# A change to a kernel

A Trainium2 kernel in raw Bass. Each change is traced through the code before it is run; then its result is given, and at the end why.

## The inputs

From the reference program:

~~~python
kernel_name = 'mk_metaformer_d1_conv_nhwc256_r2_0e5ce5'
~~~

The reference program's inputs, by name, type and shape:

~~~text
x: float32 [1, 192, 192, 128]
L0_conv_l_pair: float32 [1, 192, 192, 128]
L0_conv_protein_pair: float32 [1, 192, 192, 128]
L0_conv_inter_pair: float32 [1, 192, 192, 128]
L0_conv_z_mask: float32 [1, 192, 192]
L0_conv_ln_g: float32 [128]
L0_conv_ln_b: float32 [128]
L0_conv_lnc_g: float32 [64]
L0_conv_lnc_b: float32 [64]
L0_conv_Wg1: float32 [128, 64]
L0_conv_bg1: float32 [64]
L0_conv_Wg2: float32 [128, 64]
L0_conv_bg2: float32 [64]
L0_conv_Wg3: float32 [128, 64]
L0_conv_bg3: float32 [64]
L0_conv_W1: float32 [128, 64]
L0_conv_b1: float32 [64]
L0_conv_W2: float32 [128, 64]
L0_conv_b2: float32 [64]
L0_conv_W3: float32 [128, 64]
L0_conv_b3: float32 [64]
L0_conv_Wend: float32 [128, 128]
L0_conv_bend: float32 [128]
L0_conv_Wsum: float32 [64, 128]
L0_conv_bsum: float32 [128]
L0_ffn_Wr: float32 [128, 8]
L0_ffn_br: float32 [8]
L0_ffn_W1: float32 [8, 128, 256]
L0_ffn_b1: float32 [8, 256]
L0_ffn_W2: float32 [8, 256, 128]
L0_ffn_b2: float32 [8, 128]
L0_ffn_gamma: float32 [128]
L0_ffn_beta: float32 [128]
~~~

## The kernel

This version passes the check below. Parts that the changes do not touch are left out, as marked.

~~~python
from contextlib import ExitStack
import concourse.bass as bass
from concourse import mybir
F32 = mybir.dt.float32
F32R = mybir.dt.float32r
I32 = mybir.dt.int32
ALU = mybir.AluOpType
ACT = mybir.ActivationFunctionType
AX = mybir.AxisListType
P = 128
N = 192
CH = 128
# ... lines 13 to 15 left out
NBLK = N // BLOCK_A
# ... lines 17 to 22 left out
TOKENS = N * N
EXPERTS = 8
FF = 256
NCHUNK = 2 * FF // P
CAPACITY = -(-TOKENS * 5 // (4 * EXPERTS))
# ... lines 28 to 30 left out
CHUNKS = ((0, 8), (8, 16), (16, 24))
# ... lines 32 to 36 left out
class Chain:
    def __init__(self, eng, sem):
        self.eng, self.sem, self.count = eng, sem, 0
    def link(self, ins):
        self.count += 1
        ins.then_inc(self.sem, 1)
        self.eng.wait_ge(self.sem, self.count)
def load_tiles(eng, dst, src, n, sem, tiles=(0, TPB)):
# ... lines 45 to 69 left out
def ln_step(nc, dve, step, stepped, before, stats, work, channels, mulv, addv, rstd, shift, plus=0.0):
    v = nc.vector
    mean2, m2, diff, sq, var, t = (work[:, k, :] for k in range(6))
# ... lines 73 to 76 left out
        ins = v.tensor_tensor(work[:, 0:2, :].rearrange("p k w -> p w k"), stats[:, :, 1:3], stats[:, :, 4:6], ALU.add)
    elif step == 1:
        ins = v.tensor_tensor(diff, stats[:, :, 1], stats[:, :, 4], ALU.subtract)
    elif step == 2:
        ins = v.scalar_tensor_tensor(sq, diff, 0.25 * mulv, diff, ALU.mult, ALU.mult)
    elif step == 3:
        ins = v.scalar_tensor_tensor(var, m2, mulv / channels, sq, ALU.mult, ALU.add)
    elif step == 4:
        ins = v.tensor_scalar(var, var, addv, None, ALU.add)
    elif step < 5 + RSQRT_STEPS:
        ins = rsqrt_step(v, step - 5, y, t, var)
    else:
        ins = v.scalar_tensor_tensor(shift, mean2, -0.5, y, ALU.mult, ALU.mult)
# ... lines 90 to 97 left out
    mean2, m2, diff, sq, var, t = (part(work[:, q]) for q in range(6))
# ... lines 99 to 103 left out
        ins = v.tensor_tensor(work[:, 0:2, lo:hi, :].rearrange("p q k w -> p (k w) q"), of[:, :, 1:3], of[:, :, 4:6], ALU.add)
    elif step == 1:
        ins = v.tensor_tensor(diff, of[:, :, 1], of[:, :, 4], ALU.subtract)
    elif step == 2:
        ins = v.scalar_tensor_tensor(sq, diff, 0.25, diff, ALU.mult, ALU.mult)
# ... lines 109 to 112 left out
        ins = v.tensor_scalar(var, var, EPS5, None, ALU.add)
    elif step < 5 + RSQRT_STEPS:
        ins = rsqrt_step(v, step - 5, y, t, var)
    else:
        ins = v.scalar_tensor_tensor(shift, mean2, -0.5, y, ALU.mult, ALU.mult)
    ins.then_inc(stepped, 1)
def setup_parts(nc, d, s, ctx, ps):
    sb = lambda name, shape, dt=F32: ctx.enter_context(nc.sbuf_tensor(name, shape, dt))
    sem = lambda name: ctx.enter_context(nc.semaphore(name))
# ... lines 122 to 131 left out
    loaded, ident_made, const_made = sem("setup_loaded"), sem("ident_made"), sem("const_made")
    folds_made, folded, zm_turned, own = sem("folds_made"), sem("folded"), sem("zm_turned"), sem("setup_own")
# ... lines 134 to 145 left out
        half = slice(HID * h, HID * h + HID)
        more_loads += [(lnc_g[half, :], col(d["lnc_g"])), (lnc_b[half, :], col(d["lnc_b"])), (ws_raw[half, :], d["Wsum"])]
    n_loads = len(loads)
    def sync(sp):
        for dst, src in loads[0::2]:
            sp.dma_start(dst, src).then_inc(loaded, 16)
    def scalar(act):
        for dst, src in loads[1::2]:
            act.dma_start(dst, src).then_inc(loaded, 16)
    def gpsimd(pool):
        for dst, src in more_loads:
            pool.dma_start(dst, src).then_inc(more_loaded, 16)
        nc.gpsimd.memset(s["ident"][:], 0.0).then_inc(ident_made, 1)
        pool.wait_ge(ident_made, 1)
        nc.gpsimd.affine_select(out=s["ident"][:], in_=s["ident"][:], compare_op=ALU.not_equal, fill=1.0,
                                base=0, pattern=[[-1, P]], channel_multiplier=1).then_inc(ident_made, 1)
        nc.gpsimd.memset(s["ones"][:], 1.0).then_inc(const_made, 1)
        nc.gpsimd.memset(zeros[:], 0.0).then_inc(const_made, 1)
        nc.gpsimd.memset(s["ws2"][:], 0.0).then_inc(const_made, 1)
    def vector_first(dve):
        dve.wait_ge(const_made, 3)
        dve.wait_ge(loaded, 16 * n_loads)
        dve.wait_ge(more_loaded, 16 * len(more_loads))
        chain = Chain(dve, own)
        v = nc.vector
        chain.link(v.tensor_tensor(ln_b[:], ln_b[:], ln_g[:], ALU.subtract))
        chain.link(v.tensor_tensor(lnc_b[:], lnc_b[:], lnc_g[:], ALU.subtract))
        v.tensor_scalar(fold[:], zeros[:], ln_b[:, 0:1], 1.0 / CH, ALU.add, ALU.mult).then_inc(folds_made, 1)
        v.tensor_scalar(foldc[:], zeros[0:HID, :], lnc_b[0:HID, 0:1], 1.0 / HID, ALU.add, ALU.mult).then_inc(folds_made, 1)
        chain.link(v.tensor_scalar(bias_row[:, 0:512], bias_row[:, 0:512], 1.0 / CH, None, ALU.mult))
        v.tensor_scalar(bias_row[:, 512:640], bias_row[:, 512:640], 1.0 / HID, None, ALU.mult).then_inc(folds_made, 1)
# ... lines 177 to 196 left out
        ident = s["ident"]
        for bank, cols in ((2, slice(0, P)), (3, slice(P, N)), (4, slice(64, N))):
# ... lines 199 to 203 left out
        nc.tensor.matmul(ps[:, 0, :], s["ones"][0:1, :], bias_row[:, 0:512], start=False, stop=True).then_inc(folded, 1)
        nc.tensor.matmul(ps[:, 1, 0:CH], foldc[:], ws_raw[0:HID, :], start=True, stop=False)
        nc.tensor.matmul(ps[:, 1, 0:CH], s["ones"][0:1, :], bias_row[:, 512:640], start=False, stop=True).then_inc(folded, 1)
# ... lines 207 to 245 left out
def chain_step(nc, dve, step, stepped, before, stats, work, parts, rstd, shift, ready):
    v = nc.vector
    tiles = stats.shape[1]
    mean2, m2, diff, sq, var, t = (work[:, q, 0:tiles] for q in range(6))
# ... lines 250 to 253 left out
        ins = v.tensor_tensor(work[:, 0:2, 0:tiles].rearrange("p q w -> p w q"), stats[:, :, 1:3], stats[:, :, 4:6], ALU.add)
    elif step == 1:
        ins = v.tensor_tensor(diff, stats[:, :, 1], stats[:, :, 4], ALU.subtract)
    elif step == 2:
        ins = v.scalar_tensor_tensor(sq, diff, 0.25, diff, ALU.mult, ALU.mult)
    elif step == 3:
        ins = v.scalar_tensor_tensor(var, m2, 1.0 / CH, sq, ALU.mult, ALU.add)
# ... lines 261 to 264 left out
        ins = rsqrt_step(v, step - 5, y, t, var)
    elif step == LN_STEPS - 1:
        ins = v.scalar_tensor_tensor(shift, mean2, -0.5, y, ALU.mult, ALU.mult)
# ... lines 268 to 292 left out
def project_phase(nc, d, s):
    with ExitStack() as ctx:
        sb = lambda name, shape, dt=F32: ctx.enter_context(nc.sbuf_tensor(name, shape, dt))
        sem = lambda name: ctx.enter_context(nc.semaphore(name))
# ... lines 297 to 311 left out
        loaded = [[sem(f"loaded_{name}_{k}") for k in range(len(CHUNKS))] for name, _, _ in PASSES]
        statted = [sem("statted_early"), sem("statted_late")]
        coefs_ready, own, pool_passed = [sem("early_ready"), sem("late_ready")], sem("coef_stepped_a"), sem("pool_passed_a")
        q_made = sem("q_made")
        normed_act, normed_pool = sem("normed_act"), sem("normed_pool")
        turned, copied, projected = sem("turned"), sem("copied"), sem("projected")
# ... lines 318 to 322 left out
        block = ctx.enter_context(nc.Block())
# ... lines 324 to 340 left out
        def _(sp):
# ... lines 342 to 397 left out
        def norm(wait, engine_op, sem_out, n, G, which, last):
            if ahead(G, 3, last) is None:
                return
            count, (i, g, t0, size) = ahead(G, 3, last)
            if g == 0 or (i == 3 and t0 == IP_SPLIT):
                chain = chain_of(i, t0)[0]
                wait(coefs_ready[chain], n + count // NG_A + 1 + (chain == LATE and i == 3))
            for t in which(i, t0, size):
                ins = engine_op(tiles_in[i][:, t, :], coef_at(i, 0, t), coef_at(i, 1, t))
            ins.then_inc(sem_out, 1)
        @block.scalar
        def _(act):
            def op(x, r, b):
                return nc.scalar.activation(x, x, ACT.Identity, bias=b, scale=r)
            def copy_turned(n, count, grp):
                i, g, t0, size = grp
                act.wait_ge(turned, NG_A * n + count + 1)
                need(act, projected, NG_A * n + count - 1)
                if i == 0:
                    for k, (lo, _) in enumerate(CHUNKS):
                        if t0 == lo:
                            need(act, stored_xT[k], 16 * (n + count // NG_A))
                nc.scalar.copy(turned_x(count, i, t0, size), psT[:, count % 2, 0:size * P]).then_inc(copied, 1)
# ... lines 421 to 441 left out
        def _(pool):
# ... lines 443 to 474 left out
        def _(pe):
# ... lines 476 to 479 left out
            def turn(n, count, grp):
                i, g, t0, size = grp
                pe.wait_ge(normed_act, NG_A * n + count + 1)
                pe.wait_ge(normed_pool, NG_A * n + count + 1)
                need(pe, copied, NG_A * n + count - 1)
                for j in range(size):
                    ins = nc.tensor.transpose(psT[:, count % 2, j * P:j * P + P], tiles_in[i][:, t0 + j, :], s["ident"][:])
                ins.then_inc(turned, 1)
# ... lines 488 to 502 left out
        def _(dve):
            v = nc.vector
            chains = 0
            def stats_of(n, i, t):
# ... lines 507 to 509 left out
                chain, at = chain_of(i, t)
# ... lines 511 to 527 left out
            def body(n, last):
                for G, (i, g, t0, size) in enumerate(GROUPS_A):
# ... lines 530 to 533 left out
                    for k in range(max(len(coefs), len(tiles))):
                        if k < len(coefs):
                            chain, ahead_by, step = coefs[k]
# ... lines 537 to 576 left out
def mix_buffers(s):
    shared = s["shared"]
    X = 2 * TPB * CH
# ... lines 580 to 584 left out
def ffn_inputs(s):
    shared = s["shared"]
    X, H, B = 2 * TPB * CH, 8 * CH, TPB * CH
    return (shared[:, X + H:X + H + B].rearrange("p (t c) -> p t c", t=TPB),
            shared[:, X:X + H].rearrange("p (r t c) -> p r t c", r=2, t=4))
def triangle_phase(nc, d, s):
    with ExitStack() as ctx:
        sb = lambda name, shape, dt=F32: ctx.enter_context(nc.sbuf_tensor(name, shape, dt))
        sem = lambda name: ctx.enter_context(nc.semaphore(name))
# ... lines 594 to 604 left out
        loaded = s["operands_loaded"]
        turned, copied, summed, taken = sem("turned_b"), sem("copied_b"), sem("summed_b"), sem("taken_b")
        packed_act, packed_pool, packed_dve = sem("packed_act"), sem("packed_pool"), sem("packed_dve")
        block = ctx.enter_context(nc.Block())
# ... lines 609 to 621 left out
        def _(sp):
# ... lines 623 to 636 left out
        def _(pe):
            ident = s["ident"]
            def turn(Q):
                g, par, q = place(Q)
                if q == 0:
                    pe.wait_ge(loaded[par], 16 * N_LOADS * (g // 2 + 2 - par))
                need(pe, copied, Q - 1)
                wide, high = psT[:, Q % 2, 0, 0:2 * N], psT[:, Q % 2, 1, 0:2 * N]
                ends = lambda ap: ap.rearrange("p (e j) -> p e j", e=2)[:, :, P:N]
                for half, a in ((wide, 0), (high, P)):
                    for e in range(2):
                        nc.tensor.transpose(half[:, N * e:N * e + P], row(par, "ab1_low", a, 2 * q + e), ident[:])
                    ins = nc.tensor.transpose(ends(half), row(par, "ab1_high", a, 2 * q), ident[:])
                ins.then_inc(turned, 1)
# ... lines 651 to 672 left out
        def _(act):
            for Q in range(PAIRS_B):
                may_pack(act, Q)
                nc.scalar.copy(pp_now[:, Q % 2], pair_of(pp_low, Q)).then_inc(packed_act, 1)
                act.wait_ge(turned, Q + 1)
                nc.scalar.copy(ab1T[:, Q % 2].rearrange("p e j -> p (e j)"), psT[:, Q % 2, 0, 0:2 * N])
                nc.scalar.copy(sta_now[0:64, Q % 2].rearrange("p e j -> p (e j)"), psT[0:64, Q % 2, 1, 0:2 * N]).then_inc(copied, 1)
        @block.gpsimd
        def _(pool):
            for Q in range(PAIRS_B):
                may_pack(pool, Q)
                nc.gpsimd.tensor_copy(lp_now[:, Q % 2], pair_of(lp_low, Q))
                nc.gpsimd.tensor_copy(mov_now[:, Q % 2], pair_of(mov_high, Q)).then_inc(packed_pool, 1)
        @block.vector
        def _(dve):
# ... lines 688 to 692 left out
            def add(tiles, part):
# ... lines 694 to 702 left out
PAIRS = TPB // 2
CHUNK_OF = [k for k, (lo, hi) in enumerate(CHUNKS) for _ in range(lo, hi)]
def mix_phase(nc, d, s):
    with ExitStack() as ctx:
        sb = lambda name, shape, dt=F32: ctx.enter_context(nc.sbuf_tensor(name, shape, dt))
        sem = lambda name: ctx.enter_context(nc.semaphore(name))
# ... lines 709 to 711 left out
        coef_t, coef_2 = coefs[:, :, :, TRI_KIND, :], coefs[:, :, :, X2_KIND, :]
# ... lines 713 to 723 left out
        tri_normed_pool, turned, copied, projected, gated, tri_projected = (
# ... lines 725 to 729 left out
        y_made, x2_made, routed = sem("y_made"), sem("x2_made"), s["routed"]
        block = ctx.enter_context(nc.Block())
# ... lines 732 to 749 left out
        def to_measure(m, par, j):
            if isinstance(m, int) and (m, par) == (0, 0):
                block = (0, 1) if j < PAIRS // 2 else (1, 0)
# ... lines 753 to 755 left out
        def _(sp):
# ... lines 757 to 769 left out
            for par in range(2):
                for k in range(len(CHUNKS)):
                    sp.wait_ge(stored[par][k], 16 * NBLK // 2)
        def norm_tri(wait, op, sem_out, m, par, j, which):
# ... lines 774 to 776 left out
            if not isinstance(m, int) or PAIRS * n + j > 3:
                wait(turned, PAIRS * n + j - 3)
# ... lines 779 to 781 left out
        def _(act):
            def op(out, x, r, b):
                return nc.scalar.activation(out, x, ACT.Identity, bias=b, scale=r)
            def copy_turned(m, par, j):
                c = PAIRS * (2 * m + par) + j
                act.wait_ge(turned, c + 1)
                need(act, tri_projected, c - 1)
                nc.scalar.copy(triT[:, j % 2, :], psT[:, j % 2, 0:P]).then_inc(copied, 1)
# ... lines 790 to 805 left out
        def _(pool):
# ... lines 807 to 810 left out
            def slot(m, par, j):
# ... lines 812 to 816 left out
                pool.wait_ge(y_made, PAIRS * n + j + 1)
# ... lines 818 to 820 left out
                if not isinstance(m, int) or m > 0:
                    pool.wait_ge(routed, PAIRS * (n - 2) + j + 1)
                nc.gpsimd.tensor_tensor(x2[:, par, 2 * j:2 * j + 2, :], y[:, j % 2], x_in[:, par, 2 * j:2 * j + 2, :],
                                        ALU.add).then_inc(x2_made, 1)
# ... lines 825 to 828 left out
        def _(pe):
            w_end = s["w_all"][:, 6 * HID:6 * HID + CH]
            def turn(m, par, j):
                c = PAIRS * (2 * m + par) + j
                need(pe, copied, c - 1)
                pe.wait_ge(tri_normed_act, c + 1)
                pe.wait_ge(tri_normed_pool, c + 1)
                nc.tensor.transpose(psT[:, j % 2, 0:P], tri_n[:, j % 4].rearrange("p t c -> p (t c)"), s["ident"][:]
                                    ).then_inc(turned, 1)
            def slot(m, par, j):
# ... lines 839 to 860 left out
                if there(rm, rpar):
                    if pair == 0:
                        pe.wait_ge(coefs2_ready, 2 * rm + rpar + 1)
                    if pair % 2 == 1:
# ... lines 865 to 867 left out
                            ins = nc.tensor.matmul(s["psR"][32 * k:32 * k + 1, 0:CH], coef_2[:, rpar, 0, t:t + 1], x2[:, rpar, t, :],
                                                   start=False, stop=ends)
                        ins.then_inc(routed, 2)
            nc.tensor.matmul(s["psR"][:, 0:CH], s["ones"][0:HID, :], s["ws2"][0:HID, CH:2 * CH], start=True, stop=False)
# ... lines 872 to 874 left out
        def _(dve):
# ... lines 876 to 883 left out
            def coef_step(m, par, step):
# ... lines 885 to 896 left out
                elif step == LN_STEPS:
                    dve.wait_ge(stepped, before + LN_STEPS)
                    if tri_there:
                        v.tensor_scalar(now[:, 1, TRI_KIND, :], now[:, 1, TRI_KIND, :], 1.0, None, ALU.add).then_inc(shifted_t, 1)
                    if x2_there:
                        v.tensor_copy(s["coef_2"][:, :, bass.ds(TPB * (n - 2), TPB)], coef_2[:, par]).then_inc(coefs2_ready, 1)
# ... lines 903 to 906 left out
            def stats_x2(m, par, j):
                n = 2 * m + par
                dve.wait_ge(x2_made, PAIRS * n + j + 1)
# ... lines 910 to 940 left out
def load_x2(eng, d, s, n, k):
    lo, hi = CHUNKS[k]
    eng.dma_start(s["x2"][:, lo:hi, :].rearrange("p t c -> p (t c)"),
                  d["s_x2"][bass.ds(n, 1), :, lo * CH:hi * CH].rearrange("o p c -> (o p) c")).then_inc(s["x2_loaded"][k], 16)
def norm_x2(nc, s, n, g, i):
    t = 4 * g + i
    r, b = (s["coef_2"][:, q, bass.ds(TPB * n + t, 1)] for q in range(2))
# ... lines 948 to 1094 stand in the diff
            for lo, hi in (((0, 6),) if n < NBLK - 2 else ((0, 3), (3, 6)) if n < NBLK - 1 else ((0, 4), (4, 6)))]
CHAIN_D = {G: c for c, (first, end) in enumerate(CHAINS_D) for G in range(first, end)}
CHAIN_SPLIT = 7
STEPS_D = {}
for _c, (_first, _end) in enumerate(CHAINS_D):
    for _step in range(LN_STEPS):
        STEPS_D.setdefault(_end + 1 + (_step >= CHAIN_SPLIT and _end < SLOTS_D), []).append((_c, _step))
# ... lines 1102 to 1114 left out
U_RING = 4
def ffn_phase(nc, d, s):
    with ExitStack() as ctx:
        sb = lambda name, shape, dt=F32: ctx.enter_context(nc.sbuf_tensor(name, shape, dt))
        sem = lambda name: ctx.enter_context(nc.semaphore(name))
        G4 = 4 * CH
        x2 = s["x2"]
        x2b, vv, o_buf = sb("x2_beta", [P, 2, TPB, CH]), sb("ffn_sum", [P, 2, TPB, CH]), sb("out_buf", [P, TPB, CH])
        xh, xb, u = s["xh_d"], sb("xh_b2", [P, 3, 4, CH]), sb("u_d", [P, U_RING, 4, CH])
        xT_high, xT_low = sb("xT_high", [P, 2, G4], F32R), sb("xT_low", [P, 2, G4], F32R)
        hT = sb("hT", [P, 2, NCHUNK, G4])
# ... lines 1126 to 1132 stand in the diff
        xb_made, x2b_made, v_made, u_made, u_made_dve, u_made_pool, scaled, final = (
            sem(k) for k in ("xb_made", "x2b_made", "v_made", "u_made", "u_made_dve", "u_made_pool", "scaled", "final"))
        split = sem("split_d")
        statted, stepped = sem("statted_d"), sem("coef_stepped_d")
        block = ctx.enter_context(nc.Block())
# ... lines 1138 to 1143 left out
        def _(sp):
            def store(G):
                n, par, g = place(G)
                k = g // 2
                lo, hi = CHUNKS[k]
                sp.wait_ge(final, G + 1)
                if hi <= LOW:
                    sp.dma_start(d["out"][bass.ds(BLOCK_A * n + lo, hi - lo), 0:P, :].rearrange("a b c -> b a c"),
                                 o_buf[:, lo:hi, :]).then_inc(stored[k], 16)
                else:
# ... lines 1154 to 1159 stand in the diff
                    sp.wait_ge(x2b_made, S + 1)
                    load_x2(sp, d, s, S // NG + 1, S % NG // 2)
                for G in SCALED_IN.get(S - 1, []):
                    if G % 2 == 1:
                        store(G)
            for k in range(len(CHUNKS)):
                sp.wait_ge(stored[k], 16 * CHUNK_DMAS[k] * NBLK)
        def chain_done(eng, G):
            eng.wait_ge(stepped, LN_STEPS * (CHAIN_D[G] + 1))
# ... lines 1169 to 1174 left out
        @block.scalar
        def _(act):
            def op(out, x, r, b):
                return nc.scalar.activation(out, x, ACT.Identity, bias=b, scale=r)
            def copy_turned(G):
# ... lines 1180 to 1186 stand in the diff
                        act.wait_ge(raised, NCHUNK * S + f + 1)
# ... lines 1188 to 1194 stand in the diff
                    need(act, final, G - U_RING + 1)
                    scale_op(op, G, range(2) if G in HALVED_D else range(4), u_made)
        @block.tensor
        def _(pe):
            def turn(G):
                pe.wait_ge(normed, G + 1)
                need(pe, split, G - 1)
                for i in range(4):
                    ins = nc.tensor.transpose(psT[:, G % 2, i * P:i * P + P], xh[:, G % 2, i, :], s["ident"][:])
                ins.then_inc(turned, 1)
            def lower(G):
                pe.wait_ge(gelued, NCHUNK * (G + 1))
# ... lines 1207 to 1227 stand in the diff
        @block.gpsimd
        def _(pool):
            def op(out, x, r, b):
                return nc.gpsimd.tensor_scalar(out, x, r, b, ALU.mult, ALU.add)
            def spread(row):
                return row.unsqueeze(1).broadcast_to([P, 4, CH])
            def times_gamma(G):
# ... lines 1235 to 1242 left out
                nc.gpsimd.tensor_tensor(u[:, G % U_RING], u[:, G % U_RING], spread(s["gamma"][:]), ALU.mult).then_inc(scaled, 1)
            def add_rows(G):
# ... lines 1245 to 1247 left out
                need(pool, v_made, G - 2)
                nc.gpsimd.tensor_tensor(xb[:, G % 3], xh[:, G % 2], spread(s["b2"][:]), ALU.add).then_inc(xb_made, 1)
                if 4 * g == CHUNKS[k][0]:
                    pool.wait_ge(loaded[k], 16 * (n + 1))
# ... lines 1252 to 1257 stand in the diff
                    times_gamma(G)
                if S + 1 < SLOTS_D:
                    add_rows(S + 1)
        @block.vector
        def _(dve):
            v = nc.vector
            def norm(G, i):
                n, par, g = place(G)
                if i == 0:
                    k = CHUNK_OF[4 * g]
                    if 4 * g == CHUNKS[k][0]:
                        dve.wait_ge(loaded[k], 16 * (n + 1))
                    need(dve, turned, G - 1)
                    need(dve, xb_made, G - 1)
                norm_x2(nc, s, n, g, i)
            def split_low(G):
                dve.wait_ge(copied, G + 1)
                need(dve, raised, NCHUNK * (G - 1))
                v.tensor_tensor(xT_low[:, G % 2, :], psT[:, G % 2, :], xT_high[:, G % 2, :].bitcast(F32), ALU.subtract
                                ).then_inc(split, 1)
# ... lines 1278 to 1293 left out
                        coef[:, par, 0, tiles], coef[:, par, 1, tiles])
            def add_residual(G):
                n, par, g = place(G)
# ... lines 1297 to 1303 stand in the diff
                need(dve, final, G - U_RING + 1)
                scale_op(lambda out, x, r, b: v.tensor_scalar(out, x, r, b, ALU.mult, ALU.add), G, range(2, 4), u_made_dve)
            def finish(G):
                n, par, g = place(G)
                k = CHUNK_OF[4 * g]
                dve.wait_ge(scaled, G + 1)
                if 4 * g == CHUNKS[k][0]:
# ... lines 1311 to 1317 stand in the diff
                    if 2 <= S < SLOTS_D + 2:
                        stats_of(S - 2, i)
                for i in range(4):
                    if S + 2 < SLOTS_D:
# ... lines 1322 to 1328 stand in the diff
                        scale_late(G)
                for link in STEPS_D.get(S, []):
                    coef_step(*link)
                if S < SLOTS_D:
# ... lines 1333 to 1339 left out
def metaformer_kernel(nc, x, l_pair, protein_pair, inter_pair, z_mask, ln_g, ln_b, lnc_g, lnc_b, Wg1, bg1, Wg2, bg2,
                      Wg3, bg3, W1, b1, W2, b2, W3, b3, Wend, bend, Wsum, bsum, Wr, br, W1e, b1e, W2e, b2e, gamma, beta, out):
    grid = lambda ap: ap.rearrange("o a b c -> (o a) b c")
    d = dict(x=grid(x), lp=grid(l_pair), pp=grid(protein_pair), ip=grid(inter_pair), zm=z_mask.rearrange("o a b -> (o a) b"),
             ln_g=ln_g, ln_b=ln_b, lnc_g=lnc_g, lnc_b=lnc_b, Wg1=Wg1, bg1=bg1, Wg2=Wg2, bg2=bg2, Wg3=Wg3, bg3=bg3,
             W1=W1, b1=b1, W2=W2, b2=b2, W3=W3, b3=b3, Wend=Wend, bend=bend, Wsum=Wsum, bsum=bsum,
             Wr=Wr, br=br, W1e=W1e, b1e=b1e, W2e=W2e, b2e=b2e, gamma=gamma, beta=beta, out=grid(out))
# ... lines 1347 to 1352 left out
    with ExitStack() as ctx:
        s = {}
        for name, shape in (("ident", [P, P]), ("ones", [P, P]), ("w_all", [P, 6 * HID + CH]), ("ws2", [P, 2 * CH]),
                            ("mask", [P, NBLK * TPB]), ("coef_2", [P, 2, NBLK * TPB]),
                            ("w1", [P, 2 * FF]), ("w2", [P, NCHUNK, CH]), ("b1", [P, NCHUNK]), ("b2", [P, CH]),
                            ("gamma", [P, CH]), ("beta", [P, CH])):
# ... lines 1359 to 1361 left out
        s["x2_loaded"] = [ctx.enter_context(nc.semaphore(f"loaded_d_{k}")) for k in range(len(CHUNKS))]
        s["normed_d"], s["routed"] = (ctx.enter_context(nc.semaphore(k)) for k in ("normed_d", "routed"))
        chunk_sems = lambda name: [ctx.enter_context(nc.semaphore(f"{name}_{k}")) for k in range(len(CHUNKS))]
        s["loaded_x"] = [chunk_sems(f"loaded_xc{par}") for par in range(2)]
        s["loaded_xT"] = [chunk_sems(f"loaded_xT{par}") for par in range(2)]
        s["operands_loaded"] = [ctx.enter_context(nc.semaphore(f"loaded_{k}")) for k in ("even", "odd")]
        s["shared"] = ctx.enter_context(nc.sbuf_tensor("shared", [P, SPARE + len(PASSES) * TPB * CH], F32))
        s["operands"] = operand_views(s["shared"])
        s["x2"], s["xh_d"] = ffn_inputs(s)
        with nc.sbuf_tensor("tri", [P, NBLK * TPB, HID], F32) as tri:
# ... lines 1372 to 1381 stand in the diff
_FFN = ['Wr', 'br', 'W1', 'b1', 'W2', 'b2', 'gamma', 'beta']
_INS = ['x'] + ['L0_conv_' + n for n in _CONV] + ['L0_ffn_' + n for n in _FFN]
def kernel(**inputs):
# ... lines 1385 to 1398 left out
~~~

## The check

Each version is built for the chip and then run in the instruction-level simulator with its race detector on. The run must end, and the outputs must be finite and agree with the reference within bounds. A version can fail by a data race, a semaphore race, a deadlock, NaN or inf, wrong values, a read of memory that it has not written, or a refusal by the build. The simulator fills memory that was never written with NaN and refuses most reads of bytes that still belong to an earlier tile.

## Change 1, to the kernel above

~~~diff
--- before.py
+++ after.py
@@ -948,147 +948,168 @@
     ins = nc.vector.tensor_scalar(s["xh_d"][:, g % 2, i, :], s["x2"][:, t, :], r, b, ALU.mult, ALU.add)
     if i == 3:
         ins.then_inc(s["normed_d"], 1)
-def route_phase(nc, d, s):
-    with ExitStack() as ctx:
-        sb = lambda name, shape, dt=F32: ctx.enter_context(nc.sbuf_tensor(name, shape, dt))
-        sem = lambda name: ctx.enter_context(nc.semaphore(name))
-        E = EXPERTS
-        wr, br = sb("wr", [CH, E]), sb("br", [1, E])
-        shift_sum = sb("shift_sum", [P, 1])
-        mean, mean_col = sb("mean_rows", [P, CH]), sb("mean_col", [CH, 1])
-        vec = sb("router_rows", [1, 12, E])
-        scal = sb("router_scalars", [1, 16])
-        sq = sb("router_squares", [1, 3, E, E])
-        pick = sb("router_picks", [1, 2, E])
-        pick_v = sb("router_pick_v", [1, 2, E])
-        chosen, w_pair = sb("chosen", [1, 2], I32), sb("w_pair", [1, 2])
-        chosen_f, val = sb("chosen_f", [1, 2]), sb("chosen_val", [1, 2])
-        w_col = sb("w_col", [P, 2])
-        w2_raw, b2_raw = sb("w2_raw", [P, NCHUNK, CH]), sb("b2_raw", [1, 2, CH])
-        b2_row, b1_rows = sb("b2_row", [1, CH]), sb("b1_rows", [NCHUNK, P])
-        ps = ctx.enter_context(nc.psum_tensor("ps_route", [P, 4, 512], F32))
-        loaded, below_made, own, own_a = sem("route_loaded"), sem("below_made"), sem("dve_own_r"), sem("act_exp")
-        summed_shift, mean_made, turned, mean_kept, logits = (
-            sem(k) for k in ("summed_shift", "mean_made", "mean_turned", "mean_kept", "logits"))
-        max_made, probs_ready, gap_made, chosen_made, experts_loaded = (
-            sem(k) for k in ("max_made", "probs_ready", "gap_made", "chosen_made", "experts_loaded"))
-        weights_made, weights_spread, b1_turned, b2_made, b2_spread = (
-            sem(k) for k in ("weights_made", "weights_spread", "b1_turned", "b2_made", "b2_spread"))
-        block = ctx.enter_context(nc.Block())
-        affine_loaded = sem("affine_loaded")
-        below = sq[:, 2]
-        @block.gpsimd
-        def _(pool):
-            nc.gpsimd.memset(below, 1.0).then_inc(below_made, 1)
-            pool.wait_ge(below_made, 1)
-            nc.gpsimd.affine_select(out=below, in_=below, compare_op=ALU.is_gt, fill=0.0, base=0,
-                                    pattern=[[1, E], [-1, E]], channel_multiplier=0).then_inc(below_made, 1)
-        @block.sync
-        def _(sp):
-            sp.dma_start(wr[:], d["Wr"]).then_inc(loaded, 16)
-            sp.dma_start(br[:], d["br"].rearrange("(o e) -> o e", o=1)).then_inc(loaded, 16)
-            for k in range(len(CHUNKS)):
-                load_x2(sp, d, s, 0, k)
-            for k in ("gamma", "beta"):
-                sp.dma_start(s[k][:], d[k].rearrange("(o c) -> o c", o=1).broadcast_to([P, CH])).then_inc(affine_loaded, 16)
-            sp.wait_ge(chosen_made, 1)
-            for k in range(2):
-                e = sp.value_load(chosen[0:1, k:k + 1], min_val=0, max_val=E - 1)
-                at = bass.ds(e, 1)
-                half = slice(k * FF // P, (k + 1) * FF // P)
-                sp.dma_start(s["w1"][:, k * FF:(k + 1) * FF], d["W1e"][at].rearrange("o c f -> (o c) f")).then_inc(experts_loaded, 16)
-                sp.dma_start(w2_raw[:, half, :], d["W2e"][at].rearrange("o (c p) d -> p (o c) d", p=P)).then_inc(experts_loaded, 16)
-                sp.dma_start(b1_rows[half, :], d["b1e"][at].rearrange("o (c p) -> (o c) p", p=P)).then_inc(experts_loaded, 16)
-                sp.dma_start(b2_raw[0:1, k, :], d["b2e"][at]).then_inc(experts_loaded, 16)
-            sp.wait_ge(experts_loaded, 8 * 16)
-            sp.wait_ge(affine_loaded, 2 * 16)
-        @block.tensor
-        def _(pe):
-            ones = s["ones"]
-            pe.wait_ge(summed_shift, 1)
-            nc.tensor.matmul(ps[:, 0, 0:1], ones[:], shift_sum[:], start=True, stop=False)
-            pe.wait_ge(mean_made, 1)
-            nc.tensor.matmul(ps[:, 0, 0:1], mean[:], ones[:, 0:1], start=False, stop=True).then_inc(turned, 1)
-            pe.wait_ge(mean_kept, 1)
-            pe.wait_ge(loaded, 32)
-            nc.tensor.matmul(ps[0:1, 1, 0:E], mean_col[:], wr[:], start=True, stop=False)
-            nc.tensor.matmul(ps[0:1, 1, 0:E], ones[0:1, 0:1], br[:], start=False, stop=True).then_inc(logits, 1)
-            pe.wait_ge(weights_made, 1)
-            nc.tensor.matmul(ps[:, 2, 0:2], ones[0:1, :], w_pair[:], start=True, stop=True).then_inc(weights_spread, 1)
-            pe.wait_ge(experts_loaded, 8 * 16)
-            nc.tensor.transpose(ps[:, 0, 0:NCHUNK], b1_rows[:], s["ident"][0:NCHUNK, 0:NCHUNK]).then_inc(b1_turned, 1)
-            pe.wait_ge(b2_made, 1)
-            nc.tensor.matmul(ps[:, 3, 0:CH], ones[0:1, :], b2_row[:], start=True, stop=True).then_inc(b2_spread, 1)
-        @block.scalar
-        def _(act):
-            act.wait_ge(max_made, 1)
-            nc.scalar.activation(vec[:, 0], ps[0:1, 1, 0:E], ACT.Exp, bias=scal[:, 0:1], accum_out=scal[:, 1:2]).then_inc(own_a, 1)
-            act.wait_ge(probs_ready, 1)
-            nc.scalar.activation(vec[:, 3], vec[:, 2], ACT.Exp, bias=scal[:, 3:4], accum_out=scal[:, 4:5]).then_inc(own_a, 1)
-            act.wait_ge(gap_made, 1)
-            nc.scalar.activation(scal[:, 6:7], scal[:, 5:6], ACT.Exp).then_inc(own_a, 1)
-        @block.vector
-        def _(dve):
-            chain = Chain(dve, own)
-            v = nc.vector
-            L = chain.link
-            v.reduce_sum(shift_sum[:], s["coef_2"][:, 1, :], AX.X).then_inc(summed_shift, 1)
-            dve.wait_ge(s["routed"], PAIRS * NBLK)
-            v.tensor_copy(mean[:], s["psR"][:, 0:CH]).then_inc(mean_made, 1)
-            dve.wait_ge(turned, 1)
-            v.tensor_scalar(mean_col[:], ps[:, 0, 0:1], 1.0 / TOKENS, None, ALU.mult).then_inc(mean_kept, 1)
-            dve.wait_ge(logits, 1)
-            L(v.reduce_max(scal[:, 2:3], ps[0:1, 1, 0:E], AX.X))
-            v.tensor_scalar(scal[:, 0:1], scal[:, 2:3], -1.0, None, ALU.mult).then_inc(max_made, 1)
-            dve.wait_ge(own_a, 1)
-            L(v.reciprocal(scal[:, 7:8], scal[:, 1:2]))
-            L(v.tensor_scalar(vec[:, 1], vec[:, 0], scal[:, 7:8], None, ALU.mult))
-            L(v.tensor_scalar(vec[:, 2], vec[:, 1], CAPACITY / TOKENS, None, ALU.min))
-            L(v.reduce_max(scal[:, 2:3], vec[:, 2], AX.X))
-            v.tensor_scalar(scal[:, 3:4], scal[:, 2:3], -1.0, None, ALU.mult).then_inc(probs_ready, 1)
-            by_f = vec[:, 2].unsqueeze(1).broadcast_to([1, E, E])
-            by_e = vec[:, 2].unsqueeze(2).broadcast_to([1, E, E])
-            dve.wait_ge(below_made, 2)
-            v.tensor_tensor(sq[:, 0], by_f, by_e, ALU.is_gt)
-            L(v.tensor_tensor(sq[:, 1], by_f, by_e, ALU.is_equal))
-            L(v.tensor_tensor(sq[:, 1], sq[:, 1], below, ALU.mult))
-            L(v.tensor_tensor(sq[:, 0], sq[:, 0], sq[:, 1], ALU.add))
-            v.reduce_sum(vec[:, 4], sq[:, 0], AX.X)
-            L(v.reduce_sum(vec[:, 5], below, AX.X))
-            for k in range(2):
-                ins = v.tensor_scalar(pick[:, k], vec[:, 4], float(k), None, ALU.is_equal)
-            L(ins)
-            L(v.tensor_tensor(pick_v[:], pick[:], vec[:, 5].unsqueeze(1).broadcast_to([1, 2, E]), ALU.mult))
-            L(v.reduce_sum(chosen_f[:], pick_v[:], AX.X))
-            v.tensor_copy(chosen[:], chosen_f[:]).then_inc(chosen_made, 1)
-            dve.wait_ge(own_a, 2)
-            L(v.reciprocal(scal[:, 8:9], scal[:, 4:5]))
-            L(v.tensor_scalar(vec[:, 6], vec[:, 3], scal[:, 8:9], None, ALU.mult))
-            L(v.tensor_tensor(pick_v[:], pick[:], vec[:, 6].unsqueeze(1).broadcast_to([1, 2, E]), ALU.mult))
-            L(v.reduce_sum(val[:], pick_v[:], AX.X))
-            v.tensor_tensor(scal[:, 5:6], val[:, 1:2], val[:, 0:1], ALU.subtract).then_inc(gap_made, 1)
-            dve.wait_ge(own_a, 3)
-            L(v.tensor_scalar(scal[:, 9:10], scal[:, 6:7], 1.0, None, ALU.add))
-            L(v.reciprocal(w_pair[:, 0:1], scal[:, 9:10]))
-            v.tensor_tensor(w_pair[:, 1:2], scal[:, 6:7], w_pair[:, 0:1], ALU.mult).then_inc(weights_made, 1)
-            dve.wait_ge(s["x2_loaded"][0], 16)
-            for g in range(2):
-                for k in range(4):
-                    norm_x2(nc, s, 0, g, k)
-            dve.wait_ge(weights_spread, 1)
-            L(v.tensor_copy(w_col[:], ps[:, 2, 0:2]))
-            dve.wait_ge(experts_loaded, 8 * 16)
-            L(v.tensor_scalar(b2_raw[:, 1, :], b2_raw[:, 1, :], w_col[0:1, 1:2], None, ALU.mult))
-            v.scalar_tensor_tensor(b2_row[:], b2_raw[:, 0, :], w_col[0:1, 0:1], b2_raw[:, 1, :], ALU.mult, ALU.add).then_inc(b2_made, 1)
-            for k in range(2):
-                half = slice(k * FF // P, (k + 1) * FF // P)
-                v.tensor_scalar(s["w2"][:, half, :], w2_raw[:, half, :], w_col[:, k:k + 1], None, ALU.mult)
-            L(v.tensor_copy(s["w1_high"][:], s["w1"][:]))
-            v.tensor_tensor(s["w1_low"][:], s["w1"][:], s["w1_high"][:].bitcast(F32), ALU.subtract)
-            dve.wait_ge(b2_spread, 1)
-            v.tensor_copy(s["b2"][:], ps[:, 3, 0:CH])
-            dve.wait_ge(b1_turned, 1)
-            v.tensor_copy(s["b1"][:], ps[:, 0, 0:NCHUNK])
+def route_parts(nc, d, s, sb, sem, psH, psY):
+    E = EXPERTS
+    wr, br = sb("wr", [CH, E]), sb("br", [1, E])
+    shift_sum = sb("shift_sum", [P, 1])
+    mean, mean_col = sb("mean_rows", [P, CH]), sb("mean_col", [CH, 1])
+    vec = sb("router_rows", [1, 12, E])
+    scal = sb("router_scalars", [1, 16])
+    sq = sb("router_squares", [1, 3, E, E])
+    pick = sb("router_picks", [1, 2, E])
+    pick_v = sb("router_pick_v", [1, 2, E])
+    pick_col, pick_w, b2_weights = sb("pick_col", [E, 2]), sb("pick_w", [E, 2]), sb("b2_weights", [E, P])
+    chosen, w_pair = sb("chosen", [1, 2], I32), sb("w_pair", [1, 2])
+    chosen_f, val = sb("chosen_f", [1, 2]), sb("chosen_val", [1, 2])
+    w_col = sb("w_col", [P, 2])
+    w2_raw = sb("w2_raw", [P, NCHUNK, CH])
+    b1_all, b2_all = sb("b1_all", [E, FF]), sb("b2_all", [E, CH])
+    loaded, below_made, own, own_a = sem("route_loaded"), sem("below_made"), sem("dve_own_r"), sem("act_exp")
+    biases_loaded = sem("biases_loaded")
+    summed_shift, mean_made, turned, mean_kept, logits = (
+        sem(k) for k in ("summed_shift", "mean_made", "mean_turned", "mean_kept", "logits"))
+    max_made, probs_ready, gap_made, picks_made, chosen_made = (
+        sem(k) for k in ("max_made", "probs_ready", "gap_made", "picks_made", "chosen_made"))
+    w1_loaded, w2_loaded = ([sem(f"{name}_loaded_{k}") for k in range(2)] for name in ("w1", "w2"))
+    weights_made, weights_spread, picks_turned, picks_kept, w_col_made = (
+        sem(k) for k in ("weights_made", "weights_spread", "picks_turned", "picks_kept", "w_col_made"))
+    b1_summed, b2_weighted, b2_summed, gelu_ready = (sem(k) for k in ("b1_summed", "b2_weighted", "b2_summed", "gelu_ready"))
+    affine_loaded, w1_made, w2_made, b1_made, b2_made = (sem(k) for k in ("affine_loaded", "w1_made", "w2_made", "b1_made", "b2_made"))
+    below = sq[:, 2]
+    half_of = lambda k: slice(k * FF // P, (k + 1) * FF // P)
+    def load_expert(eng, k):
+        eng.wait_ge(chosen_made, 1)
+        at = bass.ds(eng.value_load(chosen[0:1, k:k + 1], min_val=0, max_val=E - 1), 1)
+        eng.dma_start(s["w1"][:, k * FF:(k + 1) * FF], d["W1e"][at].rearrange("o c f -> (o c) f")).then_inc(w1_loaded[k], 16)
+        eng.dma_start(w2_raw[:, half_of(k), :], d["W2e"][at].rearrange("o (c p) d -> p (o c) d", p=P)).then_inc(w2_loaded[k], 16)
+    def sync(sp):
+        sp.dma_start(wr[:], d["Wr"]).then_inc(loaded, 16)
+        sp.dma_start(br[:], d["br"].rearrange("(o e) -> o e", o=1)).then_inc(loaded, 16)
+        for k in range(len(CHUNKS)):
+            load_x2(sp, d, s, 0, k)
+        sp.dma_start(b1_all[:], d["b1e"]).then_inc(biases_loaded, 16)
+        sp.dma_start(b2_all[:], d["b2e"]).then_inc(biases_loaded, 16)
+        for k in ("gamma", "beta"):
+            sp.dma_start(s[k][:], d[k].rearrange("(o c) -> o c", o=1).broadcast_to([P, CH])).then_inc(affine_loaded, 16)
+        load_expert(sp, 0)
+    def scalar(act):
+        act.wait_ge(max_made, 1)
+        nc.scalar.activation(vec[:, 0], psH[0:1, 1, 0:E], ACT.Exp, bias=scal[:, 0:1], accum_out=scal[:, 1:2]).then_inc(own_a, 1)
+        act.wait_ge(probs_ready, 1)
+        nc.scalar.activation(vec[:, 3], vec[:, 2], ACT.Exp, bias=scal[:, 3:4], accum_out=scal[:, 4:5]).then_inc(own_a, 1)
+        load_expert(act, 1)
+        act.wait_ge(gap_made, 1)
+        nc.scalar.activation(scal[:, 6:7], scal[:, 5:6], ACT.Exp).then_inc(own_a, 1)
+    def gpsimd(pool):
+        nc.gpsimd.memset(below, 1.0).then_inc(below_made, 1)
+        pool.wait_ge(below_made, 1)
+        nc.gpsimd.affine_select(out=below, in_=below, compare_op=ALU.is_gt, fill=0.0, base=0,
+                                pattern=[[1, E], [-1, E]], channel_multiplier=0).then_inc(below_made, 1)
+        pool.wait_ge(w_col_made, 1)
+        for k in range(2):
+            pool.wait_ge(w2_loaded[k], 16)
+            nc.gpsimd.tensor_scalar(s["w2"][:, half_of(k), :].rearrange("p f c -> p (f c)"),
+                                    w2_raw[:, half_of(k), :].rearrange("p f c -> p (f c)"),
+                                    w_col[:, k:k + 1], None, ALU.mult).then_inc(w2_made, 1)
+        pool.wait_ge(affine_loaded, 2 * 16)
+        pool.wait_ge(b2_made, 1)
+    def tensor_first(pe):
+        ones = s["ones"]
+        pe.wait_ge(summed_shift, 1)
+        nc.tensor.matmul(psH[:, 0, 0:1], ones[:], shift_sum[:], start=True, stop=False)
+        pe.wait_ge(mean_made, 1)
+        nc.tensor.matmul(psH[:, 0, 0:1], mean[:], ones[:, 0:1], start=False, stop=True).then_inc(turned, 1)
+        pe.wait_ge(mean_kept, 1)
+        pe.wait_ge(loaded, 32)
+        nc.tensor.matmul(psH[0:1, 1, 0:E], mean_col[:], wr[:], start=True, stop=False)
+        nc.tensor.matmul(psH[0:1, 1, 0:E], ones[0:1, 0:1], br[:], start=False, stop=True).then_inc(logits, 1)
+        pe.wait_ge(picks_made, 1)
+        for k in range(2):
+            ins = nc.tensor.matmul(psY[0][0:E, k:k + 1], pick[:, k, :], ones[0:1, 0:1], start=True, stop=True)
+        ins.then_inc(picks_turned, 1)
+    def tensor_late(pe):
+        pe.wait_ge(picks_kept, 1)
+        pe.wait_ge(biases_loaded, 2 * 16)
+        for f in range(NCHUNK):
+            k, c = divmod(f, FF // P)
+            ins = nc.tensor.matmul(psY[0][:, 8 + f:9 + f], b1_all[:, c * P:c * P + P], pick_col[:, k:k + 1], start=True, stop=True)
+        ins.then_inc(b1_summed, 1)
+        pe.wait_ge(weights_made, 1)
+        nc.tensor.matmul(psH[:, 2, 0:2], s["ones"][0:1, :], w_pair[:], start=True, stop=True).then_inc(weights_spread, 1)
+        pe.wait_ge(b2_weighted, 1)
+        nc.tensor.matmul(psY[0][:, P:P + CH], b2_weights[:], b2_all[:], start=True, stop=True).then_inc(b2_summed, 1)
+    def vector_first(dve, norm_first):
+        chain = Chain(dve, own)
+        v = nc.vector
+        L = chain.link
+        v.reduce_sum(shift_sum[:], s["coef_2"][:, 1, :], AX.X).then_inc(summed_shift, 1)
+        dve.wait_ge(s["routed"], PAIRS * NBLK)
+        v.tensor_copy(mean[:], s["psR"][:, 0:CH]).then_inc(mean_made, 1)
+        dve.wait_ge(turned, 1)
+        v.tensor_scalar(mean_col[:], psH[:, 0, 0:1], 1.0 / TOKENS, None, ALU.mult).then_inc(mean_kept, 1)
+        dve.wait_ge(logits, 1)
+        L(v.reduce_max(scal[:, 2:3], psH[0:1, 1, 0:E], AX.X))
+        v.tensor_scalar(scal[:, 0:1], scal[:, 2:3], -1.0, None, ALU.mult).then_inc(max_made, 1)
+        dve.wait_ge(own_a, 1)
+        L(v.reciprocal(scal[:, 7:8], scal[:, 1:2]))
+        L(v.tensor_scalar(vec[:, 1], vec[:, 0], scal[:, 7:8], None, ALU.mult))
+        L(v.tensor_scalar(vec[:, 2], vec[:, 1], CAPACITY / TOKENS, None, ALU.min))
+        L(v.reduce_max(scal[:, 2:3], vec[:, 2], AX.X))
+        v.tensor_scalar(scal[:, 3:4], scal[:, 2:3], -1.0, None, ALU.mult).then_inc(probs_ready, 1)
+        by_f = vec[:, 2].unsqueeze(1).broadcast_to([1, E, E])
+        by_e = vec[:, 2].unsqueeze(2).broadcast_to([1, E, E])
+        dve.wait_ge(below_made, 2)
+        v.tensor_tensor(sq[:, 0], by_f, by_e, ALU.is_gt)
+        L(v.tensor_tensor(sq[:, 1], by_f, by_e, ALU.is_equal))
+        L(v.tensor_tensor(sq[:, 1], sq[:, 1], below, ALU.mult))
+        L(v.tensor_tensor(sq[:, 0], sq[:, 0], sq[:, 1], ALU.add))
+        v.reduce_sum(vec[:, 4], sq[:, 0], AX.X)
+        L(v.reduce_sum(vec[:, 5], below, AX.X))
+        for k in range(2):
+            ins = v.tensor_scalar(pick[:, k], vec[:, 4], float(k), None, ALU.is_equal)
+        L(ins)
+        L(v.tensor_tensor(pick_v[:], pick[:], vec[:, 5].unsqueeze(1).broadcast_to([1, 2, E]), ALU.mult))
+        L(v.reduce_sum(chosen_f[:], pick_v[:], AX.X))
+        v.tensor_copy(chosen[:], chosen_f[:]).then_inc(chosen_made, 1)
+        dve.wait_ge(chosen_made, 1)
+        v.sem_inc(picks_made, 1)
+        dve.wait_ge(own_a, 2)
+        L(v.reciprocal(scal[:, 8:9], scal[:, 4:5]))
+        L(v.tensor_scalar(vec[:, 6], vec[:, 3], scal[:, 8:9], None, ALU.mult))
+        L(v.tensor_tensor(pick_v[:], pick[:], vec[:, 6].unsqueeze(1).broadcast_to([1, 2, E]), ALU.mult))
+        L(v.reduce_sum(val[:], pick_v[:], AX.X))
+        v.tensor_tensor(scal[:, 5:6], val[:, 1:2], val[:, 0:1], ALU.subtract).then_inc(gap_made, 1)
+        norm_first()
+        dve.wait_ge(picks_turned, 1)
+        v.tensor_copy(pick_col[:], psY[0][0:E, 0:2]).then_inc(picks_kept, 1)
+        dve.wait_ge(own_a, 3)
+        L(v.tensor_scalar(scal[:, 9:10], scal[:, 6:7], 1.0, None, ALU.add))
+        L(v.reciprocal(w_pair[:, 0:1], scal[:, 9:10]))
+        v.tensor_tensor(w_pair[:, 1:2], scal[:, 6:7], w_pair[:, 0:1], ALU.mult).then_inc(weights_made, 1)
+    def split_weights(dve, k):
+        v = nc.vector
+        cols = slice(k * FF, (k + 1) * FF)
+        dve.wait_ge(w1_loaded[k], 16)
+        v.tensor_copy(s["w1_high"][:, cols], s["w1"][:, cols]).then_inc(w1_made, 1)
+        dve.wait_ge(w1_made, 2 * k + 1)
+        v.tensor_tensor(s["w1_low"][:, cols], s["w1"][:, cols], s["w1_high"][:, cols].bitcast(F32), ALU.subtract).then_inc(w1_made, 1)
+    def vector_biases(dve):
+        v = nc.vector
+        dve.wait_ge(weights_spread, 1)
+        v.tensor_copy(w_col[:], psH[:, 2, 0:2]).then_inc(w_col_made, 1)
+        dve.wait_ge(picks_kept, 1)
+        dve.wait_ge(w_col_made, 1)
+        v.tensor_tensor(pick_w[:], pick_col[:], w_col[0:E, :], ALU.mult).then_inc(w_col_made, 1)
+        dve.wait_ge(w_col_made, 2)
+        v.tensor_scalar(b2_weights[:], s["ones"][0:E, :], pick_w[:, 0:1], pick_w[:, 1:2], ALU.mult, ALU.add).then_inc(b2_weighted, 1)
+        dve.wait_ge(b1_summed, 1)
+        v.tensor_copy(s["b1"][:], psY[0][:, 8:8 + NCHUNK]).then_inc(b1_made, 1)
+    def vector_last(dve):
+        dve.wait_ge(b2_summed, 1)
+        nc.vector.tensor_copy(s["b2"][:], psY[0][:, P:P + CH]).then_inc(b2_made, 1)
+    return dict(sync=sync, scalar=scalar, gpsimd=gpsimd, tensor_first=tensor_first, tensor_late=tensor_late,
+                vector_first=vector_first, split_weights=split_weights, vector_biases=vector_biases, vector_last=vector_last,
+                w1_made=w1_made, w2_made=w2_made, b1_made=b1_made, b2_made=b2_made, w2_loaded=w2_loaded)
 GROUPS_D = TPB // 4
 SLOTS_D = GROUPS_D * NBLK
 CHAINS_D = [(GROUPS_D * n + lo, GROUPS_D * n + hi) for n in range(NBLK)
@@ -1126,7 +1147,8 @@
         stats, work, coef = sb("stats_d", [P, TPB, 6]), sb("work_d", [P, 6, TPB]), sb("coef_d", [P, 2, 2, TPB])
         psT = ctx.enter_context(nc.psum_tensor("psT_d", [P, 2, 512], F32))
         psH = ctx.enter_context(nc.psum_tensor("psH_d", [P, NCHUNK, 512], F32))
-        psY = ctx.enter_context(nc.psum_tensor("psY_d", [P, 2, 512], F32))
+        psY = [ctx.enter_context(nc.psum_tensor("psY_d", [P, 512], F32)), s["psR"]]
+        route = route_parts(nc, d, s, sb, sem, psH, psY)
         loaded, stored = s["x2_loaded"], [sem(f"stored_out_{i}") for i in range(len(CHUNKS))]
         normed = s["normed_d"]
         turned, copied, raised, gelued, lowered = (sem(f"{k}_d") for k in ("turned", "copied", "raised", "gelued", "lowered"))
@@ -1154,6 +1176,7 @@
                     for h in range(2):
                         sp.dma_start(d["out"][bass.ds(BLOCK_A * n + HALF_A * h, HALF_A), P:N, :].rearrange("a b c -> b a c"),
                                      o_buf[64 * h:64 * h + 64, lo:hi, :]).then_inc(stored[k], 16)
+            route["sync"](sp)
             for S in range(LAST_D + 1):
                 if S + NG < SLOTS_D and S % 2 == 1:
                     sp.wait_ge(normed, S + 1)
@@ -1180,7 +1203,10 @@
                 act.wait_ge(turned, G + 1)
                 need(act, raised, NCHUNK * (G - 1))
                 nc.scalar.copy(xT_high[:, G % 2, :], psT[:, G % 2, :]).then_inc(copied, 1)
+            route["scalar"](act)
             copy_turned(0)
+            copy_turned(1)
+            act.wait_ge(route["b1_made"], 1)
             for S in range(LAST_D + 1):
                 if S < SLOTS_D:
                     for f in range(NCHUNK):
@@ -1188,7 +1214,7 @@
                         if f == 0:
                             need(act, lowered, S - 1)
                         nc.scalar.activation(hT[:, S % 2, f, :], psH[:, f, :], ACT.Gelu, bias=s["b1"][:, f:f + 1]).then_inc(gelued, 1)
-                if S + 1 < SLOTS_D:
+                if 1 <= S < SLOTS_D - 1:
                     copy_turned(S + 1)
                 for G in SCALED_IN.get(S, []):
                     chain_done(act, G)
@@ -1207,21 +1233,29 @@
                 need(pe, v_made, G - 1)
                 for i in range(4):
                     for f in range(NCHUNK):
-                        ins = nc.tensor.matmul(psY[:, G % 2, i * CH:i * CH + CH], hT[:, G % 2, f, i * P:i * P + P],
+                        ins = nc.tensor.matmul(psY[G % 2][:, i * CH:i * CH + CH], hT[:, G % 2, f, i * P:i * P + P],
                                                s["w2"][:, f, :], start=(f == 0), stop=(f == NCHUNK - 1))
                 ins.then_inc(lowered, 1)
+            route["tensor_first"](pe)
             turn(0)
+            turn(1)
+            route["tensor_late"](pe)
             for G in range(SLOTS_D):
                 pe.wait_ge(copied, G + 1)
                 pe.wait_ge(split, G + 1)
                 for f in range(NCHUNK):
+                    if G == 0:
+                        pe.wait_ge(route["w1_made"], 2 + 2 * (f * P // FF))
                     need(pe, gelued, NCHUNK * (G - 1) + f + 1)
                     high, low = (s[w][:, f * P:f * P + P] for w in ("w1_high", "w1_low"))
                     nc.tensor.matmul(psH[:, f, :], high, xT_high[:, G % 2, :], start=True, stop=False)
                     nc.tensor.matmul(psH[:, f, :], high, xT_low[:, G % 2, :], start=False, stop=False)
                     nc.tensor.matmul(psH[:, f, :], low, xT_high[:, G % 2, :], start=False, stop=True).then_inc(raised, 1)
-                if G + 1 < SLOTS_D:
+                if 1 <= G < SLOTS_D - 1:
                     turn(G + 1)
+                if G == 1:
+                    pe.wait_ge(route["w2_made"], 2)
+                    pe.wait_ge(route["b2_made"], 1)
                 if G > 0:
                     lower(G - 1)
             lower(SLOTS_D - 1)
@@ -1252,6 +1286,7 @@
                 need(pool, final, G - 2 * NG + 1)
                 nc.gpsimd.tensor_tensor(x2b[:, par, 4 * g:4 * g + 4, :], x2[:, 4 * g:4 * g + 4, :], spread(s["beta"][:]),
                                         ALU.add).then_inc(x2b_made, 1)
+            route["gpsimd"](pool)
             add_rows(0)
             for S in range(LAST_D + 1):
                 for G in SCALED_IN.get(S - 1, []):
@@ -1297,7 +1332,7 @@
                 dve.wait_ge(lowered, G + 1)
                 dve.wait_ge(xb_made, G + 1)
                 need(dve, scaled, G - 2 * NG + 1)
-                v.tensor_tensor(vv[:, par, 4 * g:4 * g + 4, :], psY[:, G % 2, :].rearrange("p (t c) -> p t c", t=4), xb[:, G % 3],
+                v.tensor_tensor(vv[:, par, 4 * g:4 * g + 4, :], psY[G % 2][:].rearrange("p (t c) -> p t c", t=4), xb[:, G % 3],
                                 ALU.add).then_inc(v_made, 1)
             def scale_late(G):
                 chain_done(dve, G)
@@ -1311,7 +1346,17 @@
                     need(dve, stored[k], 16 * CHUNK_DMAS[k] * n)
                 tiles = slice(4 * g, 4 * g + 4)
                 v.tensor_tensor(o_buf[:, tiles, :], u[:, G % U_RING], x2b[:, par, tiles, :], ALU.add).then_inc(final, 1)
+            def norm_first():
+                for G in range(2):
+                    for i in range(4):
+                        norm(G, i)
+            route["vector_first"](dve, norm_first)
             split_low(0)
+            route["vector_biases"](dve)
+            route["split_weights"](dve, 0)
+            route["split_weights"](dve, 1)
+            split_low(1)
+            route["vector_last"](dve)
             for S in range(LAST_D + 1):
                 ready = SCALED_IN.get(S - 1, [])
                 for i in range(4):
@@ -1322,7 +1367,7 @@
                         norm(S + 2, i)
                 if S < SLOTS_D and ready:
                     finish(ready[0])
-                if S + 1 < SLOTS_D:
+                if 1 <= S < SLOTS_D - 1:
                     split_low(S + 1)
                 for G in SCALED_IN.get(S, []):
                     if G in TAIL_D:
@@ -1372,10 +1417,8 @@
             s["tri"] = tri
             project_phase(nc, d, s)
             triangle_phase(nc, d, s)
-            with nc.psum_tensor("psR", [P, 512], F32) as psR:
-                s["psR"] = psR
-                mix_phase(nc, d, s)
-                route_phase(nc, d, s)
+            s["psR"] = ctx.enter_context(nc.psum_tensor("psR", [P, 512], F32))
+            mix_phase(nc, d, s)
         ffn_phase(nc, d, s)
 _CONV = ['l_pair', 'protein_pair', 'inter_pair', 'z_mask', 'ln_g', 'ln_b', 'lnc_g', 'lnc_b', 'Wg1', 'bg1', 'Wg2', 'bg2',
          'Wg3', 'bg3', 'W1', 'b1', 'W2', 'b2', 'W3', 'b3', 'Wend', 'bend', 'Wsum', 'bsum']
~~~

### Trace

1. Hunks in order.
- 948: `route_phase` and its Block become `route_parts`. New tiles `b1_all`, `b2_all`, `pick_col`, `pick_w`, `b2_weights`; PSUM use moves to `psH` banks 0 to 2 and `psY[0]`; new semaphores, among them `w1_loaded`, `w2_loaded`, `picks_*`, `w_col_made`, `w1_made`, `w2_made`, `b1_made`.
- 1126: `psY` becomes one new bank plus `psR`.
- 1154, 1180, 1207, 1252, 1311: the route parts lead each engine's stream; `turn(1)`, `copy_turned(1)`, `split_low(1)` move ahead of the loops.
- 1297: index of `psY`.
- 1372: `psR` enters the outer `ctx`, inside the `with` of `tri`.

2. PSUM total in `ffn_phase`: `psT` 2 + `psH` 4 (NCHUNK = 512/128) + `psY[0]` 1 + `psR` 1 = 8 banks, which fits. `psR` outlives `tri`, but the two lie in different memories; the Trainium skill does not say whether release order across memories is checked. The SBUF total cannot be formed: TPB = 24 follows from CHUNKS, but SPARE is left out. Growth is about 4.5 KiB per partition, mostly `w2_raw` (2 KiB) and `b1_all` (1 KiB).

3. Deadlock? VectorE runs up to `picks_made`, `gap_made`, then `norm_first()` (`normed` reaches 2), then waits for `picks_turned`, which TensorE gives after `picks_made`. TensorE does `turn(0)`, `turn(1)`, then waits for `picks_kept`, given right after. ScalarE: `load_expert(act, 1)` needs `chosen_made`, issued before `dve.wait_ge(own_a, 2)`; the third Exp needs `gap_made`; then come the two copies. `split_low(0)` needs `copied` 1, and `vector_biases` needs `weights_spread` and `b1_summed`, all available. `b2_weighted` leads to `b2_summed`, then `vector_last` and `b2_made`. GpSimd's route part waits on its own `below_made`, on `w_col_made`, `w2_loaded`, `affine_loaded` and `b2_made`. No cycle forms.

4. Counts of the moved calls. Two calls come before the loop, and the loop covers G+1 = 2 to SLOTS_D-1 = 35 or whatever the last index is, each once. For G = 0, 1, `need(pe, split, G - 1)` asks for at most 0, and `psT[:, 0]`, `psT[:, 1]` are distinct banks. `turn(2)` at G = 1 waits for `split` 1. `w1_made` runs 1 to 4; f = 0, 1 wait for 2 and f = 2, 3 wait for 4, matching the column halves.

5. Reuse of `psH` banks 0 to 2. VectorE reads them for `mean_col`, the `reduce_max` and `w_col`. The first raise waits for `split` 1 and `w1_made` 2. The read of bank 2 into `w_col` is waited on by VectorE itself (`w_col_made`, 1) before `split_weights`. The read of bank 0 is covered by `pe.wait_ge(mean_kept, 1)`. ScalarE's Exp read of bank 1 follows `max_made` and is covered by `own_a` 1 on VectorE. All three are ordered.

6. `psY[0]` bank. Two `start=True` matmuls write columns 0 and 1; each is a whole group, and the Trainium skill, PSUM — Partial Sum Buffer, states that the start flag clears bits and not data, so both values stay. VectorE copies them out and raises `picks_kept`; TensorE waits for it before writing columns 8 to 11, then raises `b1_summed`. Is the b2 matmul kept apart from the read of columns 8 to 11? The lines in `vector_biases`:
`v.tensor_scalar(b2_weights[:], ...).then_inc(b2_weighted, 1)`
`dve.wait_ge(b1_summed, 1)`
`v.tensor_copy(s["b1"][:], psY[0][:, 8:8 + NCHUNK]).then_inc(b1_made, 1)`
and on TensorE:
`pe.wait_ge(b2_weighted, 1)`
`nc.tensor.matmul(psY[0][:, P:P + CH], b2_weights[:], b2_all[:], start=True, stop=True)`.
`b2_weighted` fires before the copy is issued. `b1_summed` is long met, so the copy starts at once, while TensorE starts its matmul on the same signal. TensorE never waits on `b1_made`; only ScalarE does. Both accesses cover 128 partitions of one bank, columns 8 to 11 against 128 to 255. The same skill page states that two engines on one bank and quadrant collide even at disjoint columns. The pair is unordered on every schedule: a bank conflict.

7. Other reads of that bank. `vector_last` waits for `b2_summed`; `lower(0)` at G = 1 waits for `b2_made`, raised by an instruction behind the b1 copy, with self-waits on `w1_made` between. `psY[1]` is `psR`, whose read into `mean` is covered by `pe.wait_ge(mean_made, 1)`. Nothing further here.

8. Semaphore `w_col_made`. Two increments come from VectorE; the second is issued only after `dve.wait_ge(w_col_made, 1)`, so GpSimd's wait for 1 always means the `w_col` copy. `w2_made` is waited at its full 2, and each DMA semaphore at its full count. `picks_made` comes from a sequencer increment after the wait on `chosen_made`, so `pick` is complete. The later rewrite of `pick_v` is as before, and `pick` is only read again.

9. Legality and values. `pick[:, k, :]` is [1, 8] stationary with output [8, 1]; `b1_all[:, c*P:c*P+P]` is [8, 128] against `pick_col[:, k:k+1]`. GpSimd's `tensor_scalar` has SBUF operands only. `b2_weights` = ones × `pick_w[:, 0]` + `pick_w[:, 1]`, so the matmul gives w0·b2[e0] + w1·b2[e1], the old `b2_row` on every partition. `b1` column f holds chunk c of expert k, as the transpose gave.

10. Removed waits. `dve.wait_ge(s["x2_loaded"][0], 16)` is replaced by `norm(0, 0)`, which waits for `loaded[0]` 16; tiles 4 to 7 lie in the same chunk. `gamma` and `beta` are read on GpSimd after `affine_loaded`, `b2` after `b2_made`, `b1` on ScalarE after `b1_made`. The reload of `x2` chunk 0 waits for `normed` and `x2b_made` as before. `shift_sum` reads `coef_2` after the end of the `mix_phase` block. Lines 1138 to 1143 and 1333 to 1339 are left out.

11. Weighing. The one fault that the printed lines show is step 6: the TensorE write and the VectorE read of the `psY[0]` bank have no order, and both are released by the same increment. A refusal for SBUF space or release order would come earlier but cannot be shown. The bytes are disjoint, so a pass is possible if the detector tracks bytes alone, but the check counts bank conflicts. The forecast is a data race on that bank.

Verdict before the run: it fails with a data race (chance of passing: 24 in 100).

### Result

The version failed with a data race.

~~~text
PsumBankConflict: PSUM bank conflict (core 0): PE WRITE(psY_d) and the earlier DVE READ(psY_d) both use PSUM bank 7, partitions 0-31, and nothing orders them: the earlier instruction is DVE instruction #3146 and engine PE is only synchronized with DVE instructions through #3145.
Prior Instruction I-24507 : DVE TensorCopy wait:S[b1_summed]>=1 out=[dt.float32@b1_set:[[4, 128], [1, 4]]] in=[dt.float32@psY_d_set+8:[[512, 128], [1, 4]]]  update:S[b1_made]++1
Current Instruction I-20852 :  PE Matmult wait:S[b2_weighted]>=1 out=[dt.float32@psY_d_set+128:[[512, 128], [1, 128]]] in=[dt.float32@b2_all_set:[[128, 8], [1, 128]], dt.float32@b2_weights_set:[[128, 8], [1, 128]]] start_tensor_calc=True stop_tensor_calc=True tile_size=(32, 128) tile_position=(0, 0)  update:S[b2_summed]++1
~~~

## Trying a fix

Step 6 found this fault: DVE #3146 is the `s["b1"]` copy from `psY_d` bank 7, and the Matmult's `b2_weighted` wait covers DVE only through #3145. The matmul needs a TensorE wait on `b1_made`, which that copy already raises.

~~~diff
--- before.py
+++ after.py
@@ -1038,4 +1038,5 @@
         nc.tensor.matmul(psH[:, 2, 0:2], s["ones"][0:1, :], w_pair[:], start=True, stop=True).then_inc(weights_spread, 1)
         pe.wait_ge(b2_weighted, 1)
+        pe.wait_ge(b1_made, 1)
         nc.tensor.matmul(psY[0][:, P:P + CH], b2_weights[:], b2_all[:], start=True, stop=True).then_inc(b2_summed, 1)
     def vector_first(dve, norm_first):
~~~

The copy raises `b1_made` on completion, so the write of columns 128 to 255 follows the read of columns 8 to 11. No cycle arises: the copy needs only `b1_summed`, which TensorE raises earlier, and ScalarE's wait for the same count of 1 is undisturbed. The other printed uses of bank 7 and of `psH` are ordered. What remains is a fault that the stop hid, perhaps in left-out lines; a pass is likely. Chance of passing: 86 in 100.

The patched version passed the check.

The run confirms that the wait on `b1_made` clears the bank conflict and that the check finds no second fault behind it; the patched version was not run on a chip. The patch cures the fault: the b2 matmul now starts after the b1 copy has ended. It gives up only the overlap of those two instructions, and the shared bank stays.

## Why change 1 failed

The deciding rule is in the Trainium skill, PSUM — Partial Sum Buffer: two engines may not use one bank and quadrant at once, even at disjoint columns. Before the change the two results stood in separate banks, `ps[:, 0, 0:NCHUNK]` and `ps[:, 3, 0:CH]`, so the copy and the b2 matmul needed no order. A chip is harmed when the two overlap in time: the run ends with a collision error and the reader can get wrong data (not run on a chip).

The trace in hindsight. Step 6 decided it and named the exact pair of the message. Step 2, "about 4.5 KiB per partition", is low: the tiles of `route_parts` add to 6080 bytes, about 5.9 KiB. Step 11, "both are released by the same increment", is false: the copy waits on `b1_summed`, and only the matmul waits on `b2_weighted`. Step 6's "on the same signal" is loose in the same way. Step 4's "35" was a guess resting on left-out lines; 36864 tokens over 128 × 24 likely give 12 blocks, 72 slots and a last index of 71. The results settle the doubts of steps 2 and 11: the build accepted the space and the release order, and for two engines in PSUM the check counts banks, not bytes alone.

To carry over. When a change packs several small matmul results into different columns of one PSUM bank, check for each matmul that every access of another engine to the same bank and quadrant is ordered with it, for example because the matmul's waits lead back to that access or to a compute instruction behind it on its engine, or because the access waits for the matmul. An increment from an instruction ahead of the access does not cover the access.
